# A change to a kernel

A Trainium2 kernel in raw Bass. Each change is traced through the code before it is run; then its result is given, and at the end why.

## The inputs

The reference program's inputs, by name, type and shape:

~~~text
x: float32 [8192, 128]
adj: float32 [8192, 8192]
L0_gnn_gcn_w: float32 [128, 128]
L0_gnn_gcn_b: float32 [128]
L0_gnn_ln_g: float32 [128]
L0_gnn_ln_b: float32 [128]
L0_gnn_w_in: float32 [128, 512]
L0_gnn_conv_w: float32 [256, 4]
L0_gnn_conv_b: float32 [256]
L0_gnn_w_xp: float32 [256, 40]
L0_gnn_w_dt: float32 [8, 256]
L0_gnn_b_dt: float32 [256]
L0_gnn_A_log: float32 [256, 16]
L0_gnn_D_skip: float32 [256]
L0_gnn_w_out: float32 [256, 128]
L0_ffn_W_ih: float32 [512, 128]
L0_ffn_W_hh: float32 [512, 128]
L0_ffn_b_ih: float32 [512]
L0_ffn_b_hh: float32 [512]
L0_ffn_W_lin: float32 [2, 128]
L0_ffn_b_lin: float32 [2]
L0_ffn_fw_att: float32 [1, 128]
L0_ffn_bw_att: float32 [1, 128]
~~~

## The kernel

This version passes the check below. Parts that the changes do not touch are left out, as marked.

~~~python
from contextlib import ExitStack
import numpy as np
import concourse.bass as bass
from concourse import mybir
N = 8192
D = 128
P = 128
CH = 512
NC = N // CH
BLK = N // P
PB = 4
PIECES = BLK // PB
# ... lines 13 to 15 left out
DIRECT = NC - 3
DI = 256
HV = DI // P
DS = 16
TAPS = 4
HALO = TAPS - 1
# ... lines 22 to 24 left out
SEG = 32
WARM = 32
NSEG = N // SEG
SPC = CH // SEG
HS = NSEG // 2
BG = 2
# ... lines 31 to 40 left out
VSIZE = dict(gcn_b=1, ln_g=1, ln_b=1, conv_b=HV, conv_w=HV * TAPS, b_dt=HV, d_skip=HV, fw=1, bw=1,
             a_log=HV * DS, w_lin=2, b_lin=2)
VOFF, _o = {}, 0
for _n, _s in VSIZE.items():
    VOFF[_n] = _o
    _o += _s
VTOT = _o
# ... lines 48 to 53 stand in the diff
POST_STEPS = sum(s[2] == "post" for s in SHARED)
def shared_index(step, k, pre, post):
    if isinstance(k, int):
        before = PRE_STEPS * (min(k, NC + 1) - 1) + POST_STEPS * max(0, k - 3)
    else:
        before = (PRE_STEPS + POST_STEPS) * k - (PRE_STEPS + 3 * POST_STEPS)
    names = [s[0] for s in SHARED if (pre and s[2] == "pre") or (post and s[2] == "post")]
    return before + names.index(step)
# ... lines 62 to 70 left out
def wait(eng, sem, value):
    if not (isinstance(value, int) and value <= 0):
        eng.wait_ge(sem, value)
# ... lines 74 to 83 left out
def build(nc, adj_t, x_rows, x_t, weights, vectors, lstm_bias, out_t):
# ... lines 85 to 88 left out
    xl_dram = nc.dram_tensor("xl_scratch", (NC, P, CH), F32, kind="Internal").ap()
    ctx = ExitStack()
    with ctx:
        def sb(name, shape, dt=F32):
            return ctx.enter_context(nc.sbuf_tensor(name, shape, dt))
        def sem(name):
            return ctx.enter_context(nc.semaphore(name))
        xh = sb("xh", [P, (SEG + 1) * NSEG])
        xn = xh[:, 0:N].rearrange("p (b d) -> p b d", d=D)
        hs = xh[:, :].rearrange("p (t s) -> p t s", s=NSEG)
        ring = sb("ring", [P, RING * PB * CH])
        xls = ring[:, :].rearrange("p (c t) -> p c t", c=NC)
# ... lines 101 to 105 left out
        ones_w = sb("ones_w", [P, P])
# ... lines 107 to 112 left out
        c_two = sb("c_two", [P, CH])
# ... lines 114 to 116 left out
        flag = sb("flag", [1, 1], I32)
        WORK = 29 * 1024 + 128
        work = sb("work", [P, WORK])
        at = [0]
        def carve(n):
            a = at[0]
            at[0] += n
            assert at[0] <= WORK, at[0]
            return work[:, a:a + n]
        def halves(ap):
            return ap.rearrange("p (h t) -> p h t", h=HV)
        W2 = HV * CH
# ... lines 129 to 151 stand in the diff
            return ap.rearrange("p h (t s) -> p h s t", s=SPC)
        sq_rows = work[:, 0:GB * D].rearrange("p (b d) -> p b d", d=D)
        stat = work[:, 4096:4096 + 4 * BLK].rearrange("p (k b) -> p k b", k=4)
# ... lines 155 to 162 stand in the diff
        c_st = tg_c[:, NSEG:2 * NSEG]
# ... lines 164 to 170 stand in the diff
        passes = carve(1)
        wlin = carve(P)
        tie = carve(1)
# ... lines 174 to 184 stand in the diff
            o = WOFF[name]
            return w_sb[:, o + lo:o + (WSIZE[name] if hi is None else hi)]
        def V(name, i=0):
            return v_sb[:, VOFF[name] + i:VOFF[name] + i + 1]
        bank = [ctx.enter_context(nc.psum_tensor(f"bank{i}", [P, CH], F32)) for i in range(8)]
        mixed, shared = bank[0], bank[2]
        da = [bank[1][:, :], bank[7][:, :]]
        y_bank = [bank[0], bank[6]]
        ident = xh[:, CH:CH + P]
        c_sb = [xh[:, (2 + i) * CH:(3 + i) * CH] for i in range(2)]
        b_bank = [bank[3], bank[4]]
# ... lines 196 to 208 stand in the diff
        c_row_in = [sem(f"c_row_in{i}") for i in range(2)]
        c_stored = sem("c_stored")
        row_sum, row_mean, row_centred, row_sq = sems("row_sum row_mean row_centred row_sq")
        row_var, row_ln, row_rstd, xn_ready = sems("row_var row_ln row_rstd xn_ready")
        adj_used, mixed_copied = sems("adj_used mixed_copied")
        shared_written, shared_read = sems("shared_written shared_read")
        squared, ln_ready, rstd_ready, h_ready = sems("squared ln_ready rstd_ready h_ready")
        cen_ready, pool_hc_done = sems("cen_ready pool_hc_done")
        halo_ready, tap_ready, tap_done, u_ready, sz_ready = sems("halo_ready tap_ready tap_done u_ready sz_ready")
        high_ready, r1_ready, mid_rounded, mid_ready, low_ready = sems("high_ready r1_ready mid_rounded mid_ready low_ready")
        pos_dt, exp_dt, one_dt, log_dt = sems("pos_dt exp_dt one_dt log_dt")
        less_dt = sem("less_dt")
        rem_dt, sum_dt, dt_ready, dtu_ready = sems("rem_dt sum_dt dt_ready dtu_ready")
        b_ready, c_ready, da_ready, dbu_done = sems("b_ready c_ready da_ready dbu_done")
        scan_done, state_saved, hc_done, y_added = sems("scan_done state_saved hc_done y_added")
        c_copied, y_summed, ident_ready = sems("c_copied y_summed ident_ready")
        skip_ready, y_skip, y_ready = sems("skip_ready y_skip y_ready")
        y_half_sum, y_half, last_hc = sems("y_half_sum y_half last_hc")
        x1_stored, psq_ready, prstd_ready = sems("x1_stored psq_ready prstd_ready")
        xl_ready, xl_stored, xls_in = sems("xl_ready xl_stored xls_in")
        lstm_init, guess_ready, gates_ready = sems("lstm_init guess_ready gates_ready")
        out_gate_ready, sg_ready, ig_fc_ready = sems("out_gate_ready sg_ready ig_fc_ready")
        cell_ready, tc_ready, hid_ready = sems("cell_ready tc_ready hid_ready")
        agree_ready, agree_sum, flag_ready = sems("agree_ready agree_sum flag_ready")
        flag_seen, check_step = sems("flag_seen check_step")
        logit_ready, wsel_ready, cum_ready, h2_ready = sems("logit_ready wsel_ready cum_ready h2_ready")
        a_ready, e_ready, fin_ready, inc_ready = sems("a_ready e_ready fin_ready inc_ready")
        total_ready, k_ready, x1_in, out_ready, out_done = sems("total_ready k_ready x1_in out_ready out_done")
# ... lines 237 to 251 left out
        def make_xl(eng, ops, k):
            eng.wait_ge(prstd_ready, k - 2)
            if isinstance(k, int) and k - 3 >= DIRECT:
                dest = xls[:, k - 3, :]
                eng.wait_ge(adj_used, PIECES * NC)
            else:
                dest = xlc
                wait(eng, xl_stored, 16 * (k - 3))
# ... lines 260 to 266 stand in the diff
                cols = slice(g * GB * D, (g + 1) * GB * D)
# ... lines 268 to 285 stand in the diff
                        if isinstance(k, int) and k == 0:
                            if j + 1 < XG:
                                load_x(j + 1)
                            if j == PIECES - 1:
# ... lines 290 to 295 stand in the diff
            sp.wait_ge(x1_stored, 16 * NC)
            sp.wait_ge(xl_ready, NC)
            sp.dma_start(x1_all, x1_dram.rearrange("c p t -> p c t")).then_inc(x1_in, 16)
            for i in range(NC):
                sp.wait_ge(out_ready, i + 1)
                sp.dma_start(out_t[i], final[:, i, :]).then_inc(out_done, 16)
            sp.wait_ge(out_done, 16 * NC)
        @block.tensor
        def _(pe):
            def fold_bias():
                pe.wait_ge(fold_ready, 6)
                pe.wait_ge(bias_loaded, 16)
                nc.tensor.matmul(shared[:, :], less_first[:, :], W("w_ih"), start=True, stop=False)
                nc.tensor.matmul(shared[:, :], first_row[:, :], bias_rows, start=False, stop=True).then_inc(folded, 1)
                pe.wait_ge(w_ih_ready, 1)
            def step(k, par, adj, pre, scan, post):
                if isinstance(k, int) and k == 1:
                    pe.wait_ge(consts_in, 32)
                    pe.wait_ge(consts_ready, 1)
# ... lines 315 to 317 left out
                def shared_step(name, k=k, pre=pre, post=post):
                    i = shared_index(name, k, pre, post)
                    wait(pe, shared_read, i)
# ... lines 321 to 329 left out
                    elif name in ("xc0", "xc1", "z0", "z1"):
                        b = ("xc0", "xc1", "z0", "z1").index(name)
                        pe.wait_ge(h_ready, k)
                        ins = [(W("w_in", b * P, (b + 1) * P), ht)]
                    elif name == "dbc":
                        pe.wait_ge(u_ready, k)
                        out = shared[0:XPW, :]
                        ins = [(W("w_xp", h * XPW, (h + 1) * XPW), u[1 - par][:, h, :]) for h in range(HV)]
                    elif name in ("dt0", "dt1"):
                        h = int(name[2])
# ... lines 340 to 345 stand in the diff
                    elif name == "pcen":
                        ins = [(cen_w[:, :], x1c)]
                    else:
                        pe.wait_ge(psq_ready, k - 2)
                        ins = [(mean_w[:, :], psq)]
                    for n, (a, b) in enumerate(ins):
                        if name == "out" and k == NC + 2:
                            pe.wait_ge(y_half, n + 1)
                        last = nc.tensor.matmul(out, a, b, start=(n == 0), stop=(n == len(ins) - 1))
                    last.then_inc(shared_written, 1)
# ... lines 356 to 358 left out
                def spread_c(n):
# ... lines 360 to 366 left out
                    elif n >= 2:
                        wait(pe, hc_done, hc_count(cs, n - 2, False))
# ... lines 369 to 371 left out
                def spread_b(s):
                    if s < DS - 2 and scan:
                        wait(pe, dbu_done, DS * cs + (s + 1))
                        spread(b_bank, b_ready, s + 2, s)
                    if s >= DS - 2 and pre:
# ... lines 377 to 382 left out
                        wait(pe, dbu_done, DS * (k - 1) + (n - 1))
# ... lines 384 to 388 left out
                def state_sum(n, c):
# ... lines 390 to 395 left out
                    else:
                        wait_hc(pe, c, n)
                    for h in range(HV):
# ... lines 399 to 404 stand in the diff
                        if now is not None and slot == now + part and (pre if stage == "pre" else post):
                            if name != "pvar" or not pvar_late(k):
                                shared_step(name)
                if pvar_late(k - 1):
                    shared_step("pvar", k - 1, True, True)
                for s in range(16):
                    if scan and not drains(k) and s >= 1:
                        spread_c(s - 1)
                    if drains(k):
# ... lines 414 to 419 stand in the diff
                            wait(pe, mixed_copied, k)
                        r = s % RING
                        if not scan:
                            if isinstance(k, int) and k == 0 and s * PB % GB == 0:
                                pe.wait_ge(xn_ready, s * PB // GB + 1)
                        pe.wait_ge(adj_in[r], 16 * (PIECES // RING) * k + 16 * (s // RING + 1))
                        for b in range(PB):
                            if b == PB // 2:
                                mid_slot(s)
                            j = s * PB + b
                            a = ring[:, (r * PB + b) * CH:(r * PB + b + 1) * CH]
                            last = nc.tensor.matmul(mixed[:, :], xn[:, j, :], a, start=(j == 0), stop=(j == BLK - 1))
# ... lines 432 to 437 stand in the diff
                            state_sum(s - 2, cs)
                if scan and not drains(k):
                    spread_c(DS - 1)
            iterations(step)
# ... lines 442 to 448 stand in the diff
            pe.reg_mov(go_on, 1)
            def inputs(t, b):
                return xls[:, b * (NC // 2):(b + 1) * (NC // 2), bass.ds(t * SPC, SPC)]
            def input_part(t, tau_par, b, alone=False):
                for q in range(3):
                    last = nc.tensor.matmul(cell_gates[b][tau_par][:, q * HS:(q + 1) * HS], W("w_ih", q * D, (q + 1) * D),
# ... lines 455 to 474 stand in the diff
            def two_steps(t, done, first, last_pair, from_zero=False, earlier=None):
# ... lines 476 to 482 stand in the diff
                            input_part(t + e + 1, 1 - e, b)
            def run_steps(begin, done, from_zero=False, earlier=None):
                two_steps(begin, done, True, False, from_zero, earlier)
# ... lines 486 to 496 stand in the diff
            pe.wait_ge(guess_ready, 1)
            with pe.While(lambda: pe.snap(go_on)):
                pn = pe.snap(pass_no)
                run_steps(0, 2 * SEG * pn + 2 * WARM, earlier=SEG * pn)
# ... lines 501 to 507 stand in the diff
                pe.sem_inc(flag_seen, 1)
                pe.reg_load(go_on, flag[0:1, 0:1])
                pe.reg_add(pass_no, pass_no, 1)
        @block.scalar
        def _(act):
            act.dma_start(bias_rows, lstm_bias).then_inc(bias_loaded, 16)
            act.preload_act_table_set(LN_EXP)
            act.wait_ge(consts_ready, 1)
            for g in range(XG):
# ... lines 517 to 522 left out
                nc.scalar.activation(stat[:, 2, blk], stat[:, 1, blk], ACT.Ln,
                                     bias=eps[:, :], scale=1.0 / D).then_inc(row_ln, 1)
# ... lines 525 to 529 left out
            nc.scalar.activation(a_neg[:, :], v_sb[:, o:o + HV * DS], ACT.Exp).then_inc(init_done, 1)
            def step(k, par, adj, pre, scan, post):
                cs, q = k - 2, 1 - par
                def written(name):
                    act.wait_ge(shared_written, shared_index(name, k, pre, post) + 1)
                def pre_part(s):
                    if s == 0:
                        written("gcn")
                        nc.scalar.activation(ht, shared[:, :], ACT.Relu, bias=V("gcn_b")).then_inc(shared_read, 1)
                    if s == 1:
                        written("cen")
                        nc.scalar.activation(sq, shared[:, :], ACT.Square).then_inc(squared, 1)
                        nc.scalar.activation(ht, shared[:, :], ACT.Copy).then_inc(shared_read, 1)
                    if s == 2:
                        written("var")
                        wait(act, xl_ready, k - 3)
                        nc.scalar.activation(rs, shared[:, :], ACT.Ln, bias=eps[:, :]).then_inc(ln_ready, 1)
                        act.wait_ge(ln_ready, k)
                        nc.scalar.activation(shared[:, :], rs, ACT.Exp, scale=-0.5).then_inc(rstd_ready, 1)
                    if s == 3:
                        act.wait_ge(shared_read, shared_index("var", k, pre, post) + 1)
                        nc.scalar.activation(ht, ht, ACT.Identity, bias=V("ln_b"), scale=V("ln_g")).then_inc(h_ready, 1)
                    def tap(i, dest):
                        for h in range(HV):
                            if i == 0:
                                last = nc.scalar.activation(dest[:, h, :], xc[q][:, h, i:i + CH], ACT.Identity,
                                                            bias=V("conv_b", h), scale=V("conv_w", h * TAPS + i))
                            else:
                                last = nc.scalar.activation(dest[:, h, :], xc[q][:, h, i:i + CH], ACT.Copy,
# ... lines 559 to 592 left out
                    if s == 10:
                        for h in range(HV):
                            written(f"dt{h}")
                            nc.scalar.activation(wa[:, h, :], shared[:, :], ACT.Relu, bias=V("b_dt", h)).then_inc(pos_dt, 1)
                            nc.scalar.activation(wb[:, h, :], shared[:, :], ACT.Abs, bias=V("b_dt", h)).then_inc(shared_read, 1)
                    if s == 11:
                        act.wait_ge(shared_read, shared_index("dt1", k, pre, post) + 1)
# ... lines 600 to 606 left out
                    if s == 12:
                        act.wait_ge(r1_ready, k)
                        nc.scalar.activation(bc_mid[:, :], r1[0:PARTS * BC, :], ACT.Copy).then_inc(mid_rounded, 1)
                        act.wait_ge(mid_rounded, k)
                        nc.scalar.activation(bc_parts[q][BC:2 * BC, :], bc_mid[BC:2 * BC, :], ACT.Copy).then_inc(mid_ready, 1)
                def post_part(s):
                    if s == 0:
                        for h in range(HV):
                            last = nc.scalar.activation(yv[:, h, :], u[q][:, h, :], ACT.Copy, scale=V("d_skip", h))
                        last.then_inc(skip_ready, 1)
                    if s == 13:
                        act.wait_ge(shared_read, shared_index("out", k, pre, post) + 1)
                        act.dma_start(x1_dram[k - 3], x1c).then_inc(x1_stored, 16)
                        wait(act, xl_ready, k - 3)
                        written("pcen")
                        nc.scalar.activation(psq, shared[:, :], ACT.Square).then_inc(psq_ready, 1)
                        nc.scalar.activation(xd, shared[:, :], ACT.Copy).then_inc(shared_read, 1)
                    if s == 14 and not pvar_late(k):
                        post_deviation(k, pre, post)
                def post_deviation(k, pre, post, parts=(0, 1)):
                    i = shared_index("pvar", k, pre, post)
                    if 0 in parts:
                        act.wait_ge(shared_written, i + 1)
                        nc.scalar.activation(prs, shared[:, :], ACT.Ln, bias=eps[:, :]).then_inc(shared_read, 1)
                    if 1 in parts:
                        act.wait_ge(shared_read, i + 1)
                        nc.scalar.activation(prs, prs, ACT.Exp, scale=-0.5).then_inc(prstd_ready, 1)
                def copy_c(n):
                    act.wait_ge(c_ready, c_spreads(cs, n))
# ... lines 636 to 641 stand in the diff
                    act.wait_ge(c_stored, 16 * (cs + 1))
                    wait(act, pool_hc_done, hc_count(cs, n, True) - 2)
                    act.dma_start(c_rows[b], c_dram[cs, n:n + 1, :].broadcast_to([P, CH])).then_inc(c_row_in[b], 16)
                def save_state(c, n):
                    act.wait_ge(scan_done, HV * DS * c + HV * (n + 1))
                    nc.scalar.activation(hstate[:, HV * n:HV * n + HV], hb[n % 2][:, :, CH - 1],
                                         ACT.Copy).then_inc(state_saved, 1)
                for s in range(16):
                    if scan and s >= 1 and drains(k):
                        copy_c(s - 1)
                    if pre and s == 0:
                        act.wait_ge(adj_used, PIECES * k)
                        nc.scalar.activation(m1, mixed[:, :], ACT.Copy).then_inc(mixed_copied, 1)
                    if k == 1 and s == 0:
                        act.wait_ge(folded, 1)
                        nc.scalar.activation(W("w_ih"), shared[:, :], ACT.Copy).then_inc(w_ih_ready, 1)
                    if s == 0 and pvar_late(k - 1):
                        post_deviation(k - 1, True, True, (0,))
                    if scan:
                        if s == 0:
                            act.wait_ge(dt_ready, cs + 1)
                        for h in range(HV):
                            wait(act, scan_done, HV * DS * cs + (HV * (s - 1) + h + 1))
                            nc.scalar.activation(da[h], dt[par][:, h, :], ACT.Exp,
                                                 scale=a_neg[:, h * DS + s:h * DS + s + 1]).then_inc(da_ready, 1)
                        if s > 0:
# ... lines 668 to 673 stand in the diff
                        load_c(C_LOAD[s])
                    if pre:
# ... lines 676 to 681 stand in the diff
            act.preload_act_table_set("sigmoid_and_others")
            act.wait_ge(lstm_init, 2)
            pass_no = act.alloc_register("act_pass")
# ... lines 685 to 716 stand in the diff
                act.sem_inc(flag_seen, 1)
                act.reg_load(go_on, flag[0:1, 0:1])
                act.reg_add(pass_no, pass_no, 1)
        @block.gpsimd
        def _(pool):
            nc.gpsimd.memset(cen_w[:, :], -1.0 / D).then_inc(cen_ready, 1)
            pool.wait_ge(cen_ready, 1)
            nc.gpsimd.affine_select(out=cen_w[:, :], in_=cen_w[:, :], compare_op=ALU.not_equal, fill=1.0 - 1.0 / D, base=0,
# ... lines 725 to 743 left out
            def step(k, par, adj, pre, scan, post):
                cs, q = k - 2, 1 - par
                def add_tap(s):
                    i = s - 4
                    pool.wait_ge(tap_ready, TAPS * (k - 1) + (i + 1))
                    if i > 1:
                        pool.wait_ge(tap_done, HALO * (k - 1) + (i - 1))
# ... lines 751 to 776 left out
                def make_dtu():
                    pool.wait_ge(dt_ready, k)
                    nc.gpsimd.tensor_tensor(out=dtu[q], in0=dt[q], in1=u[q], op=ALU.mult).then_inc(dtu_ready, 1)
                def post_part(s):
                    if s == 0 and not drains(k):
                        pool.wait_ge(y_added, (DS - 1) * (k - 2))
                        pool.wait_ge(skip_ready, k - 2)
                        nc.gpsimd.tensor_tensor(out=yv, in0=yv, in1=acc, op=ALU.add).then_inc(y_skip, 1)
# ... lines 785 to 787 left out
                def gate_y():
                    pool.wait_ge(y_skip, k - 2)
                    pool.wait_ge(sz_ready, k - 2)
                    nc.gpsimd.tensor_tensor(out=by_step(yp), in0=by_token(yv), in1=by_token(sz[q]), op=ALU.mult).then_inc(y_ready, 1)
# ... lines 792 to 799 left out
                def make_hc(n):
# ... lines 801 to 803 left out
                    else:
# ... lines 805 to 807 left out
                        c = c_rows[b]
                    pool.wait_ge(scan_done, HV * DS * cs + HV * (n + 1))
                    if drains(k):
                        if n < 2:
                            pool.wait_ge(y_added, (DS - 1) * (NC - 2))
                        wait(pool, y_summed, DS * (cs - (NC - 2)) + (n - 1))
                    elif n >= 2:
                        pool.wait_ge(y_added, (DS - 1) * cs + max(n - 2, 1))
                    else:
# ... lines 817 to 825 stand in the diff
                    pool.wait_ge(ident_ready, 1)
                    nc.gpsimd.affine_select(out=ident, in_=ident, compare_op=ALU.not_equal, fill=1.0, base=0,
                                            pattern=[[-1, P]], channel_multiplier=1).then_inc(ident_ready, 1)
                if drains(k) and pvar_late(k - 1):
                    make_xl(pool, nc.gpsimd, k - 1)
                for s in range(16):
                    if post and s == 0:
# ... lines 833 to 839 left out
                    if post and drains(k) and k < NC + 2 and s == (2 if k == NC else 3):
                        gate_y()
                    if pre and drains(k) and planned(k, s, "pre") == 13:
# ... lines 843 to 848 left out
                    if pre and not drains(k) and s == 13:
# ... lines 850 to 854 left out
                if post and drains(k) and k < NC + 2:
# ... lines 856 to 863 left out
            with pool.While(lambda: pool.snap(go_on)):
                pn = pool.snap(pass_no)
# ... lines 866 to 876 left out
        def _(dve):
# ... lines 878 to 913 left out
            def step(k, par, adj, pre, scan, post):
# ... lines 915 to 930 left out
                def finish_y():
# ... lines 932 to 935 left out
                    else:
                        dve.wait_ge(y_summed, DS * (k - NC))
                        for h in range(HV):
                            last = nc.vector.tensor_tensor(out=yv[:, h, :], in0=yv[:, h, :], in1=y_bank[h][:, :], op=ALU.add)
# ... lines 940 to 987 left out
                for s in range(16):
# ... lines 989 to 998 left out
                    for h in range(HV):
                        dve.wait_ge(da_ready, HV * DS * cs + (HV * s + h + 1))
                        if h == 0:
                            dve.wait_ge(dbu_done, DS * cs + s + 1)
                            wait(dve, state_saved, DS * cs + (s - 1))
                            wait_hc(dve, cs, s - 2)
                        nc.vector.tensor_tensor_scan(hb[s % 2][:, h, :], da[h], dbu[s % 2][:, h, :],
                                                     hstate[:, HV * s + h:HV * s + h + 1],
                                                     ALU.mult, ALU.add).then_inc(scan_done, 1)
# ... lines 1008 to 1019 left out
            def cell_step(t, done, between=None):
                for b in range(2):
                    seg = slice(b * HS, (b + 1) * HS)
                    dve.wait_ge(sg_ready, done + b + 1)
                    nc.vector.tensor_tensor(out=ig_fc[b].rearrange("p (k s) -> p k s", k=2),
                                            in0=sg[b][:, 0:2 * HS].rearrange("p (k s) -> p k s", k=2),
                                            in1=tg_c_half[:, b], op=ALU.mult).then_inc(ig_fc_ready, 1)
                    dve.wait_ge(ig_fc_ready, done + b + 1)
                    nc.vector.tensor_tensor(out=c_st[:, seg], in0=ig_fc[b][:, 0:HS], in1=ig_fc[b][:, HS:2 * HS],
                                            op=ALU.add).then_inc(cell_ready, 1)
                    if between is not None:
                        between[2 * b]()
                    dve.wait_ge(tc_ready, done + b + 1)
                    nc.vector.tensor_tensor(out=hs[:, t + 1, seg], in0=sg[b][:, 2 * HS:3 * HS], in1=tc[b],
                                            op=ALU.mult).then_inc(hid_ready, 1)
                    if between is not None:
                        between[2 * b + 1]()
            with dve.Fori(SEG - WARM, SEG) as t:
                cell_step(t, 2 * t - 2 * (SEG - WARM))
            dve.wait_ge(hid_ready, 2 * WARM)
            nc.vector.tensor_copy(hs[:, 0, 1:NSEG], hs[:, SEG, 0:NSEG - 1])
# ... lines 1041 to 1046 stand in the diff
                pn = dve.snap(pass_no)
                hid_base = 2 * SEG * pn + 2 * WARM
                done = SEG * pn
                def select(u, q):
                    dve.wait_ge(logit_ready, done + u + 1)
                    nc.vector.scalar_tensor_tensor(out=wsel[q], in0=l_bank[q][:, 0:NSEG], scalar=tie, in1=hs[:, u + 1, :],
                                                   op0=ALU.is_gt, op1=ALU.mult).then_inc(wsel_ready, 1)
                def accumulate(u, q):
                    dve.wait_ge(wsel_ready, done + u + 3)
                    nc.vector.tensor_tensor(out=cum[q], in0=cum[1 - q], in1=wsel[q], op=ALU.add).then_inc(cum_ready, 1)
                def own_term(u, q):
                    cols = bass.ds(u * SPC, SPC)
                    dve.wait_ge(a_ready, done + u + 3)
                    nc.vector.scalar_tensor_tensor(out=final[:, :, cols], in0=by_chunk_seg(wsel[q]), scalar=negfw,
                                                   in1=final[:, :, cols], op0=ALU.mult, op1=ALU.add).then_inc(e_ready, 1)
                def sum_term(u, q):
                    cols = bass.ds(u * SPC, SPC)
                    dve.wait_ge(e_ready, done + u + 1)
                    dve.wait_ge(cum_ready, SEG * pn + pn + u + 2)
# ... lines 1066 to 1069 left out
                base = checks * pn + links_before
                k = [0]
                def then(ins):
                    k[0] += 1
                    ins.then_inc(check_step, 1)
                    dve.wait_ge(check_step, base + k[0])
                nc.vector.memset(cum[1], 0.0).then_inc(cum_ready, 1)
# ... lines 1077 to 1083 left out
                dve.wait_ge(hid_ready, hid_base + 2 * SEG)
                E = NSEG - 1
                nc.vector.tensor_tensor(out=diff[:, E:2 * E], in0=c_st[:, 0:E], in1=c_in[:, 1:NSEG], op=ALU.subtract)
                then(nc.vector.tensor_tensor(out=diff[:, 0:E], in0=hs[:, SEG, 0:E], in1=hs[:, 0, 1:NSEG], op=ALU.subtract))
                then(nc.vector.tensor_tensor(out=diff, in0=diff, in1=diff, op=ALU.mult))
                nc.vector.tensor_tensor(out=diff[:, E:2 * E], in0=diff[:, E:2 * E], in1=c_tol, op=ALU.is_le)
                then(nc.vector.tensor_scalar(diff[:, 0:E], diff[:, 0:E], TOL * TOL, None, ALU.is_le))
                nc.vector.reduce_sum(agree, diff, axis=AX.X).then_inc(agree_ready, 1)
                nc.vector.tensor_copy(hs[:, 0, 1:NSEG], hs[:, SEG, 0:E])
                then(nc.vector.tensor_scalar(passes, passes, 1.0, None, ALU.add))
                nc.vector.tensor_scalar(alive, passes, float(NSEG), None, ALU.is_lt)
# ... lines 1095 to 1101 stand in the diff
                        part()
                nc.vector.tensor_tensor_scan(inc[:, 1:1 + NSEG], cum[1], cum[1], inc[:, 0:1], ALU.add,
                                             ALU.bypass).then_inc(inc_ready, 1)
                dve.wait_ge(inc_ready, pn + 1)
                nc.vector.tensor_tensor(out=bw_total, in0=inc[:, NSEG:1 + NSEG], in1=V("bw"), op=ALU.mult).then_inc(total_ready, 1)
                dve.wait_ge(total_ready, pn + 1)
                nc.vector.tensor_scalar(k_seg, inc[:, 0:NSEG], fwbw, bw_total, ALU.mult, ALU.add).then_inc(k_ready, 1)
                dve.wait_ge(k_ready, pn + 1)
                dve.wait_ge(fin_ready, SEG * pn + SEG)
                dve.wait_ge(flag_ready, pn + 1)
# ... lines 1112 to 1156 left out
~~~

## The check

Each version is built for the chip and then run in the instruction-level simulator with its race detector on. The run must end, and the outputs must be finite and agree with the reference within bounds. A version can fail by a data race, a semaphore race, a deadlock, NaN or inf, wrong values, a read of memory that it has not written, or a refusal by the build. The simulator fills memory that was never written with NaN and refuses most reads of bytes that still belong to an earlier tile. The race detector takes semaphore waits and drains, with what follows from them, as order. Queue order serves between TensorE's matmuls and transposes, except in the row-tile case below; on another engine it does not order a compute instruction's write after an earlier compute instruction's read, whatever the distance. It also counts as data races, when nothing orders them, two engines on one PSUM bank and 32-partition quadrant, reads included; two matmuls from different row tiles of one tiling mode into one bank and quadrant; and two Pool instructions in which different Q7 cores both read or both write the same 16 partitions, the cores being counted from each operand's start partition. A wait on an engine's compute instruction covers its earlier compute instructions. Most reads of SBUF or PSUM bytes last written under another tensor's name are refused, padding included.

## Change 1, to the kernel above

~~~diff
--- before.py
+++ after.py
@@ -48,6 +48,7 @@
 SHARED = [("gcn", 0.5, "pre"), ("cen", 1, "pre"), ("var", 2, "pre"), ("xc0", 4, "pre"), ("xc1", 4.5, "pre"),
           ("z0", 5.5, "pre"), ("z1", 6.5, "pre"), ("dbc", 9, "pre"), ("dt0", 10, "pre"), ("dt1", 10.5, "pre"),
           ("out", 11.5, "post"), ("pcen", 12.5, "post"), ("pvar", 13.5, "post")]
+O_SHARED = 9
 POOL_HC = (1, 3, 8, 10)
 C_LOAD = {0: 1, 2: 3, 6: 8, 8: 10}
 PRE_STEPS = sum(s[2] == "pre" for s in SHARED)
@@ -129,23 +130,26 @@
         dbu = [halves(carve(W2)) for _ in range(2)]
         hb = [halves(carve(W2)) for _ in range(2)]
         hc = [halves(carve(W2)) for _ in range(2)]
-        xc = [halves(carve(HV * (HALO + CH + 1))) for _ in range(2)]
         u = [halves(carve(W2)) for _ in range(2)]
         sz = [halves(carve(W2)) for _ in range(2)]
-        dt = [halves(carve(W2)) for _ in range(2)]
-        dtu = [halves(carve(W2)) for _ in range(2)]
+        dt, dtu = [None, halves(carve(W2))], [None, halves(carve(W2))]
+        yv = halves(carve(W2))
+        yp = halves(carve(W2))
+        sq, rs = carve(CH), carve(CH)
+        xt = [carve(CH) for _ in range(2)]
+        late_only = at[0]
+        x1c, xd = carve(CH), carve(CH)
+        xlc = carve(CH)
+        c_rows = [carve(CH), c_two[:, :]]
+        scanned = at[0]
+        dt[0], dtu[0] = halves(carve(W2)), halves(carve(W2))
         acc = halves(carve(W2))
-        yv = halves(carve(W2))
         pre_only = at[0]
         wa, wb, wc, wd = (halves(carve(W2)) for _ in range(4))
-        m1, ht, sq, rs = (carve(CH) for _ in range(4))
+        m1, ht = (carve(CH) for _ in range(2))
         dbc, r1 = carve(CH), carve(CH)
-        xt = [carve(CH) for _ in range(2)]
-        x1c, xd = carve(CH), carve(CH)
+        xc = [halves(carve(HV * (HALO + CH + 1))) for _ in range(2)]
         psq, prs = sq, rs
-        yp = halves(carve(W2))
-        xlc = carve(CH)
-        c_rows = [carve(CH), c_two[:, :]]
         def by_token(ap):
             return ap.rearrange("p h (s t) -> p h s t", s=SPC)
         def by_step(ap):
@@ -155,8 +159,13 @@
         at[0] = 0
         x1_all = carve(N).rearrange("p (c t) -> p c t", c=NC)
         final = carve(N).rearrange("p (c t) -> p c t", c=NC)
-        assert at[0] <= pre_only
-        at[0] = pre_only
+        assert at[0] <= late_only
+        at[0] = late_only
+        wsel = [carve(NSEG) for _ in range(2)]
+        cum = [carve(NSEG) for _ in range(2)]
+        diff = carve(2 * NSEG)[:, 0:2 * (NSEG - 1)]
+        h2 = [carve(NSEG) for _ in range(2)]
+        assert at[0] == scanned
         c_in = carve(NSEG)
         tg_c = carve(2 * NSEG)
         tg_c_half = tg_c.rearrange("p (k b s) -> p b k s", k=2, b=2)
@@ -164,7 +173,6 @@
         sg = [carve(3 * HS) for _ in range(2)]
         ig_fc = [carve(2 * HS) for _ in range(2)]
         tc = [carve(HS) for _ in range(2)]
-        diff = carve(2 * (NSEG - 1))
         c_tol = carve(NSEG - 1)
         agree = carve(1)
         alive = carve(1)
@@ -174,11 +182,11 @@
         bw_total = carve(1)
         negfw = carve(1)
         fwbw = carve(1)
-        wsel = [carve(NSEG) for _ in range(2)]
-        cum = [carve(NSEG) for _ in range(2)]
-        h2 = [carve(NSEG) for _ in range(2)]
         inc = carve(1 + NSEG)
-        k_seg = carve(NSEG)
+        assert at[0] <= pre_only
+        k_seg = c_two[:, 0:NSEG]
+        at[0] = pre_only
+        o_in = [carve(N // BG).rearrange("p (c t) -> p c t", c=NC // BG) for _ in range(BG)]
         def by_chunk_seg(ap):
             return ap.rearrange("p (c s) -> p c s", s=SPC)
         def W(name, lo=0, hi=None):
@@ -196,13 +204,15 @@
         c_bank = [bank[5], bank[6]]
         cell_gates = [[bank[0], bank[1]], [bank[2], bank[3]]]
         out_gate = [bank[4], bank[5]]
-        count_ps = bank[4]
         l_bank = [bank[6], bank[7]]
+        count_ps = bank[6][:, NSEG:NSEG + 1]
+        o_bank = [bank[2]] * O_SHARED + [bank[i] for i in (7, 1, 3, 7, 6, 7, 6)]
         def sems(names):
             return [sem(n) for n in names.split()]
         consts_in, bias_loaded = sems("consts_in bias_loaded")
         consts_ready, sel_ready, init_done, fold_ready = sems("consts_ready sel_ready init_done fold_ready")
-        folded, w_ih_ready, xl_one = sems("folded w_ih_ready xl_one")
+        folded, w_ih_ready, xl_one, xl_last, ones_stored = sems("folded w_ih_ready xl_one xl_last ones_stored")
+        o_made, o_saved, o_read, o_placed = sems("o_made o_saved o_read o_placed")
         x_in = [sem(f"x_in{i}") for i in range(XG)]
         adj_in = [sem(f"adj_in{i}") for i in range(RING)]
         xt_in = [sem(f"xt_in{i}") for i in range(2)]
@@ -260,7 +270,7 @@
             ops.tensor_tensor(out=dest, in0=xd, in1=prs, op=ALU.mult).then_inc(xl_ready, 1)
             if isinstance(k, int) and k - 3 >= DIRECT:
                 eng.wait_ge(xl_ready, k - 2)
-                ops.memset(xls[0:1, k - 3, :], 1.0).then_inc(xl_one, 1)
+                ops.memset(xls[0:1, k - 3, :], 1.0).then_inc(xl_last if k == NC + 2 else xl_one, 1)
         @block.sync
         def _(sp):
             def load_x(g):
@@ -268,18 +278,22 @@
                 sp.dma_start(xh[:, cols], x_rows[:, cols]).then_inc(x_in[g], 16)
             load_x(0)
             def step(k, par, adj, pre, scan, post):
+                if k == 2:
+                    sp.wait_ge(consts_ready, 1)
+                    sp.dma_start(xl_dram[0:DIRECT, 0, :].rearrange("c (r d) -> c r d", d=P),
+                                 ones_w[0:DIRECT, :].unsqueeze(1).broadcast_to([DIRECT, CH // P, P])).then_inc(ones_stored, 16)
                 if post:
                     wait(sp, x1_stored, 16 * (k - 4))
                     sp.dma_start(xt[1 - par], x_t[k - 3]).then_inc(xt_in[1 - par], 16)
                 if isinstance(k, int) and k == NC:
                     sp.wait_ge(xl_ready, k - 3)
-                    sp.dma_start(xl_dram[k - 4], xlc).then_inc(xl_stored, 16)
+                    sp.dma_start(xl_dram[k - 4, 1:P, :], xlc[1:P, :]).then_inc(xl_stored, 16)
                 if adj:
                     for j in range(PIECES):
                         r = j % RING
                         if j == 6 and not (isinstance(k, int) and k < 4):
                             sp.wait_ge(xl_ready, k - 3)
-                            sp.dma_start(xl_dram[k - 4], xlc).then_inc(xl_stored, 16)
+                            sp.dma_start(xl_dram[k - 4, 1:P, :], xlc[1:P, :]).then_inc(xl_stored, 16)
                         wait(sp, adj_used, PIECES * k + (j - RING + 1))
                         sp.dma_start(ring[:, r * PB * CH:(r + 1) * PB * CH],
                                      adj_t[k, :, j * PB * CH:(j + 1) * PB * CH]).then_inc(adj_in[r], 16)
@@ -290,6 +304,7 @@
                                 sp.dma_start(w_sb[:, :], weights).then_inc(consts_in, 16)
                                 sp.dma_start(v_sb[:, :], vectors).then_inc(consts_in, 16)
             iterations(step)
+            sp.wait_ge(ones_stored, 16)
             sp.wait_ge(adj_used, PIECES * NC)
             sp.wait_ge(xl_stored, 16 * DIRECT)
             sp.dma_start(xls[:, 0:DIRECT, :], xl_dram[0:DIRECT].rearrange("c p t -> p c t")).then_inc(xls_in, 16)
@@ -340,6 +355,8 @@
                         o = WOFF["w_dt"] + h * P
                         ins = [(w_sb[0:XPW, o:o + P], dbc[0:XPW, :])]
                     elif name == "out":
+                        if k == NC + 1:
+                            pe.wait_ge(o_saved, O_SHARED)
                         if k < NC + 2:
                             pe.wait_ge(y_ready, k - 2)
                         ins = [(W("w_out", h * D, (h + 1) * D), yp[:, h, :]) for h in range(HV)]
@@ -399,6 +416,19 @@
                         last = nc.tensor.matmul(y_bank[h][:, :], ident, hc[n % 2][:, h, :], start=(n == 0),
                                                 stop=(n == DS - 1))
                     last.then_inc(y_summed, 1)
+                def o_input(c):
+                    if c < O_SHARED:
+                        pe.wait_ge(xls_in, 16)
+                        pe.wait_ge(shared_read, shared_index("out", k, pre, post))
+                        wait(pe, o_saved, c)
+                    else:
+                        if c >= DIRECT:
+                            pe.wait_ge(xl_one, c - DIRECT + 1)
+                        if c < O_SHARED + 2:
+                            pe.wait_ge(scan_done, HV * DS * NC)
+                        if c >= O_SHARED + 3:
+                            pe.wait_ge(o_saved, c - 2)
+                    nc.tensor.matmul(o_bank[c][:, :], W("w_ih", 3 * D, 4 * D), xls[:, c, :], start=True, stop=True).then_inc(o_made, 1)
                 def shared_steps(s, part):
                     for name, slot, stage in SHARED:
                         now = planned(k, s, stage)
@@ -414,6 +444,15 @@
                         spread_b(s)
                         if scan:
                             spread_c(s)
+                    if k == NC + 2 and s == 0:
+                        o_input(O_SHARED)
+                    if k == NC + 2 and s == 2:
+                        o_input(O_SHARED + 1)
+                        o_input(O_SHARED + 2)
+                    if k == NC + 2 and s == 12:
+                        o_input(O_SHARED + 3)
+                    if k == NC + 2 and s == 14:
+                        o_input(O_SHARED + 4)
                     shared_steps(s, 0)
                     if adj:
                         if s == 0:
@@ -432,6 +471,8 @@
                         last.then_inc(adj_used, 1)
                     else:
                         mid_slot(s)
+                        if k == NC + 1 and 2 <= s < 2 + O_SHARED:
+                            o_input(s - 2)
                         if s < 2 and drains(k - 1):
                             state_sum(DS - 2 + s, cs - 1)
                         if scan and s >= 2:
@@ -442,7 +483,6 @@
             pe.wait_ge(lstm_init, 2)
             pe.wait_ge(w_ih_ready, 1)
             pe.wait_ge(xls_in, 16)
-            pe.wait_ge(xl_one, 1)
             pass_no = pe.alloc_register("pe_pass")
             go_on = pe.alloc_register("pe_go")
             pe.reg_mov(pass_no, 0)
@@ -455,20 +495,27 @@
                                             inputs(t, b), start=(q == 0), stop=alone and q == 2, skip_group_check=True)
                 if alone:
                     last.then_inc(gates_ready, 1)
-            def out_part(t, b, alone=False):
-                last = nc.tensor.matmul(out_gate[b][:, 0:HS], W("w_ih", 3 * D, 4 * D), inputs(t, b), start=True, stop=alone)
-                if not alone:
-                    last = nc.tensor.matmul(out_gate[b][:, 0:HS], W("w_hh", 3 * D, 4 * D), hs[:, t, b * HS:(b + 1) * HS],
-                                            start=False, stop=True)
-                last.then_inc(out_gate_ready, 1)
-            def hidden_part(t, tau_par, b, done):
-                wait(pe, hid_ready, done)
+            def o_alone(t, b):
+                nc.tensor.matmul(out_gate[b][:, 0:HS], W("w_ih", 3 * D, 4 * D), inputs(t, b), start=True,
+                                 stop=True).then_inc(out_gate_ready, 1)
+            def out_part(t, b, placed):
+                pe.wait_ge(o_placed, placed)
+                nc.tensor.matmul(out_gate[b][:, 0:HS], W("w_hh", 3 * D, 4 * D), hs[:, t, b * HS:(b + 1) * HS],
+                                 start=False, stop=True, skip_group_check=True).then_inc(out_gate_ready, 1)
+            def o_late(c):
+                if c < NC - 1:
+                    pe.wait_ge(xl_one, c - DIRECT + 1)
+                pe.wait_ge(o_saved, c - 1)
+                nc.tensor.matmul(o_bank[c][:, :], W("w_ih", 3 * D, 4 * D), xls[:, c, :], start=True, stop=True).then_inc(o_made, 1)
+            def hidden_part(t, tau_par, b, done, first=False):
+                if not first:
+                    pe.wait_ge(hid_ready, done)
                 for q in range(3):
                     last = nc.tensor.matmul(cell_gates[b][tau_par][:, q * HS:(q + 1) * HS], W("w_hh", q * D, (q + 1) * D),
                                             hs[:, t, b * HS:(b + 1) * HS],
                                             start=False, stop=(q == 2), skip_group_check=True)
                 last.then_inc(gates_ready, 1)
-                out_part(t, b)
+                out_part(t, b, done)
             def logits(u, q, earlier):
                 pe.wait_ge(wsel_ready, earlier + u + 1)
                 nc.tensor.matmul(l_bank[q][:, 0:NSEG], wlin, hs[:, u + 1, :], start=True, stop=True).then_inc(logit_ready, 1)
@@ -476,7 +523,7 @@
                 for e in range(2):
                     for b in range(2):
                         if not (from_zero and e == 0):
-                            hidden_part(t + e, e, b, 0 if first and e == 0 else done + 2 * (t + e) + (b - 1))
+                            hidden_part(t + e, e, b, done + 2 * (t + e) + (b - 1), first and e == 0)
                         if earlier is not None and b == 1 and not (first and e == 0):
                             logits(t + (e - 1), 1 - e, earlier)
                         if not (last_pair and e == 1):
@@ -486,11 +533,18 @@
                 with pe.Fori(begin + 2, SEG - 3, 2) as t:
                     two_steps(t, done, False, False, False, earlier)
                 two_steps(SEG - 2, done, False, True, False, earlier)
+            pe.wait_ge(o_saved, O_SHARED + 3)
             for b in range(2):
-                if b == 1:
-                    pe.wait_ge(xl_one, 1 + NC - DIRECT)
-                input_part(SEG - WARM, 0, b, True)
-                out_part(SEG - WARM, b, True)
+                if b == 0:
+                    input_part(SEG - WARM, 0, b, True)
+                    o_alone(SEG - WARM, b)
+                    o_late(NC - 2)
+                else:
+                    pe.wait_ge(xl_one, NC - DIRECT - 1)
+                    pe.wait_ge(xl_last, 1)
+                    input_part(SEG - WARM, 0, b, True)
+                    o_alone(SEG - WARM, b)
+                    o_late(NC - 1)
             run_steps(SEG - WARM, -2 * (SEG - WARM), from_zero=True)
             for b in range(2):
                 input_part(0, 0, b)
@@ -501,7 +555,7 @@
                 pe.wait_ge(hid_ready, 2 * SEG * pn + 2 * (WARM + SEG))
                 logits(SEG - 1, 1, SEG * pn)
                 pe.wait_ge(agree_ready, pn + 1)
-                nc.tensor.matmul(count_ps[:, 0:1], ones_w[:, :], agree, start=True, stop=True).then_inc(agree_sum, 1)
+                nc.tensor.matmul(count_ps, ones_w[:, :], agree, start=True, stop=True).then_inc(agree_sum, 1)
                 for b in range(2):
                     input_part(0, 0, b)
                 pe.wait_ge(flag_ready, pn + 1)
@@ -636,6 +690,12 @@
                     act.wait_ge(adj_used, PIECES * NC)
                     wait_hc(act, cs, n - 2)
                     nc.scalar.activation(c_sb[n % 2], c_bank[0][:, :], ACT.Copy).then_inc(c_copied, 1)
+                def save_o(c):
+                    act.wait_ge(o_made, c + 1)
+                    if c == 0:
+                        act.wait_ge(dtu_ready, NC)
+                        act.wait_ge(c_stored, 16 * NC)
+                    nc.scalar.activation(o_in[c // (NC // BG)][:, c % (NC // BG), :], o_bank[c][:, :], ACT.Copy).then_inc(o_saved, 1)
                 def load_c(n):
                     i = POOL_HC.index(n)
                     b = (len(POOL_HC) * par + i) % 2
@@ -668,6 +728,8 @@
                             save_state(cs, s - 1)
                         elif not (isinstance(k, int) and k == 2):
                             save_state(cs - 1, DS - 1)
+                    if k == NC + 1 and 3 <= s < 3 + O_SHARED:
+                        save_o(s - 3)
                     if s == 0 and pvar_late(k - 1):
                         post_deviation(k - 1, True, True, (1,))
                     if scan and not drains(k) and s in C_LOAD:
@@ -676,6 +738,11 @@
                         pre_part(planned(k, s, "pre"))
                     if post:
                         post_part(planned(k, s, "post"))
+                    if k == NC + 2 and s == 1:
+                        for c in range(O_SHARED, O_SHARED + 3):
+                            save_o(c)
+                    if k == NC + 2 and s in (14, 15):
+                        save_o(O_SHARED + 3 + s - 14)
                 if scan and k == NC:
                     copy_c(DS - 1)
             iterations(step)
@@ -685,32 +752,53 @@
             go_on = act.alloc_register("act_go")
             act.reg_mov(pass_no, 0)
             act.reg_mov(go_on, 1)
-            def cell_step(t, e, done):
+            def save_o_late(c):
+                act.wait_ge(o_made, c + 1)
+                nc.scalar.activation(o_in[1][:, c - NC // BG, :], o_bank[c][:, :], ACT.Copy).then_inc(o_saved, 1)
+            def place_o(t, b):
+                nc.scalar.activation(out_gate[b][:, 0:HS], o_in[b][:, :, bass.ds(t * SPC, SPC)], ACT.Copy).then_inc(o_placed, 1)
+            def cell_step(t, e, done, following, opening=False):
                 for b in range(2):
                     act.wait_ge(gates_ready, done + b + 1)
                     g = cell_gates[b][e]
                     nc.scalar.activation(tg_c_half[:, b, 0, :], g[:, 2 * HS:3 * HS], ACT.Tanh)
                     nc.scalar.activation(sg[b][:, 0:2 * HS], g[:, 0:2 * HS], ACT.Sigmoid).then_inc(sg_ready, 1)
                     act.wait_ge(out_gate_ready, done + b + 1)
-                    nc.scalar.activation(sg[b][:, 2 * HS:3 * HS], out_gate[b][:, 0:HS], ACT.Sigmoid)
+                    nc.scalar.activation(sg[b][:, 2 * HS:3 * HS], out_gate[b][:, 0:HS], ACT.Sigmoid).then_inc(o_read, 1)
+                    if opening:
+                        if b == 1:
+                            save_o_late(NC - 2)
+                            save_o_late(NC - 1)
+                        act.wait_ge(o_saved, NC // BG if b == 0 else NC)
+                    act.wait_ge(o_read, done + b + 1)
+                    place_o(following, b)
                     act.wait_ge(cell_ready, done + b + 1)
                     nc.scalar.activation(tc[b], c_st[:, b * HS:(b + 1) * HS], ACT.Tanh).then_inc(tc_ready, 1)
             def double(u, q, earlier):
                 act.wait_ge(a_ready, earlier + u + 1)
                 nc.scalar.activation(h2[q], hs[:, u + 1, :], ACT.Copy, scale=2.0).then_inc(h2_ready, 1)
-            with act.Fori(SEG - WARM, SEG - 1, 2) as t:
+            assert WARM == SEG
+            cell_step(0, 0, 0, 1, True)
+            cell_step(1, 1, 2, 2)
+            with act.Fori(2, SEG - 3, 2) as t:
                 for e in range(2):
-                    cell_step(t + e, e, 2 * (t + e) - 2 * (SEG - WARM))
+                    cell_step(t + e, e, 2 * (t + e), t + (e + 1))
+            cell_step(SEG - 2, 0, 2 * (SEG - 2), SEG - 1)
+            cell_step(SEG - 1, 1, 2 * (SEG - 1), 0)
             with act.While(lambda: act.snap(go_on)):
                 pn = act.snap(pass_no)
                 base = 2 * SEG * pn + 2 * WARM
-                cell_step(0, 0, base)
-                cell_step(1, 1, base + 2)
+                cell_step(0, 0, base, 1)
+                cell_step(1, 1, base + 2, 2)
                 double(0, 0, SEG * pn)
-                with act.Fori(2, SEG - 1, 2) as t:
+                with act.Fori(2, SEG - 3, 2) as t:
                     for e in range(2):
-                        cell_step(t + e, e, base + 2 * (t + e))
+                        cell_step(t + e, e, base + 2 * (t + e), t + (e + 1))
                         double(t + (e - 1), 1 - e, SEG * pn)
+                for e in range(2):
+                    t = SEG - 2 + e
+                    cell_step(t, e, base + 2 * t, (t + 1) % SEG)
+                    double(t - 1, 1 - e, SEG * pn)
                 act.wait_ge(hid_ready, base + 2 * SEG)
                 double(SEG - 1, 1, SEG * pn)
                 act.wait_ge(flag_ready, pn + 1)
@@ -817,9 +905,6 @@
                         wait(pool, y_added, (DS - 1) * cs + (n - 1))
                     nc.gpsimd.tensor_tensor(out=hc[n % 2], in0=hb[n % 2], in1=c.unsqueeze(1).broadcast_to([P, HV, CH]),
                                             op=ALU.mult).then_inc(pool_hc_done, 1)
-                if isinstance(k, int) and k == NC + 1:
-                    pool.wait_ge(xls_in, 16)
-                    nc.gpsimd.memset(xls[0:1, 0:DIRECT, :], 1.0).then_inc(xl_one, 1)
                 if drains(k) and k == NC:
                     pool.wait_ge(adj_used, PIECES * NC)
                     nc.gpsimd.memset(ident, 0.0).then_inc(ident_ready, 1)
@@ -1041,6 +1126,7 @@
             link(nc.vector.tensor_copy(c_in[:, 1:NSEG], c_st[:, 0:NSEG - 1]))
             nc.vector.tensor_copy(c_st, c_in).then_inc(guess_ready, 1)
             dve.sem_inc(wsel_ready, 2)
+            dve.wait_ge(x1_stored, 16 * NC)
             dve.wait_ge(guess_ready, 1)
             links_before = n[0]
             with dve.While(lambda: dve.snap(go_on)):
@@ -1095,7 +1181,7 @@
                 then(nc.vector.tensor_copy(c_in[:, 1:NSEG], c_st[:, 0:E]))
                 nc.vector.tensor_copy(c_st, c_in)
                 dve.wait_ge(agree_sum, pn + 1)
-                nc.vector.scalar_tensor_tensor(out=flag[:, :], in0=count_ps[0:1, 0:1], scalar=float(2 * E * P),
+                nc.vector.scalar_tensor_tensor(out=flag[:, :], in0=count_ps[0:1, :], scalar=float(2 * E * P),
                                                in1=alive[0:1, :], op0=ALU.is_lt, op1=ALU.mult).then_inc(flag_ready, 1)
                 for last in (SEG - 2, SEG - 1):
                     for part in side(last, last % 2):
~~~

### Trace

1. The hunks, in order.
 - `O_SHARED = 9`.
 - `work` is laid out anew: `late_only`, `scanned`, `pre_only`. `wsel`, `cum`, `diff`, `h2` move over `x1c`..`c_rows[0]`; LSTM state moves over `dt[0]`, `dtu[0]`, `acc`; `k_seg` moves into `c_two`; `o_in` covers `wa` onward.
 - `count_ps` moves to bank 6, column 256; `o_bank` and semaphores `xl_last`, `ones_stored`, `o_*` are new.
 - `make_xl` splits its ones increment.
 - SP writes the ones rows to `xl_dram` and stores only rows 1..127 of `xlc`.
 - PE gains `o_input`, `o_late`, `o_alone`, and an `out_part` that accumulates on placed data.
 - ACT gains `save_o`, `place_o` and a restructured `cell_step`.
 - Pool loses its `xls` memset; DVE gains an `x1_stored` wait.

2. Space, in fp32 columns. `dbu`, `hb`, `hc`, `u`, `sz` take 10240; `dt[1]`, `dtu[1]` reach 12288; `yv`, `yp` 14336; `sq`, `rs` 15360; `xt` 16384 = `late_only`. `x1_all` plus `final` is 16384, so that assert holds. `x1c`, `xd`, `xlc`, `c_rows[0]` reach 18432 = `scanned`; `wsel`, `cum`, `diff`, `h2` are 4 × 512 = 2048, so the equality holds. `dt[0]`, `dtu[0]`, `acc` reach 21504 = `pre_only`. Then 4096 + 1024 + 1024 + 2064 gives 29712, below `WORK` = 29824; `o_in` needs 8192 and ends at 29696. The LSTM items total near 2960 of the 3072 columns allowed.

3. Who still uses the bytes under `o_in`? Chunks 0..7 cover `wa`..`wd`, 8..11 cover `m1`, `ht`, `dbc`, `r1`, and 12..15 lie in `xc`. The first `save_o` waits `dtu_ready` NC and `c_stored` 16*NC. `dtu` follows `dt_ready`, which follows the softplus work in `wa`..`wd`; pre ends at k=16. Chunks 9 and up also follow `scan_done` 512 through PE. The individual readers are partly left out; nothing printed conflicts.

4. Are `wsel`, `cum`, `diff`, `h2` written while `x1c` is being stored? `dve.wait_ge(x1_stored, 16 * NC)` stands before the While loop. `xd` and `xlc` end with `xl_ready`/`xl_stored`, and `c_rows[0]` with the Pool products before the last scans. `final` now covers `yp`, `rs`, `xt`; its writers run after PE passed `xl_last` and DVE produced hidden states, so those reads are over.

5. Does row 0 of `xls` get its ones? SP at k=2 waits `consts_ready` and writes 13 × 4 × 128 values from `ones_w`, then waits `ones_stored` before reading `xl_dram` back. The `xlc` stores touch rows 1..127 only, so the regions are disjoint. Chunks 13, 14, 15 get their memsets at make_xl k = 16, 17, 18: two raise `xl_one`, the last `xl_last`. PE waits 1 for chunk 13, 2 for chunk 14, `xl_last` for 15. The Pool call makes k-1 when `pvar_late(k-1)`; the selection rule is left out, and the split keeps the last, possibly other-engine increment apart.

6. Bank 2 at k=17. `shared_index("out", 17)` = 10*16 + 3*14 = 202. The `pvar` of k=16 has index 10*15 + 3*13 + 12 = 201, so `shared_read` 202 means it was read. Chunk c then waits `o_saved` c, so each copy ends before the next matmul. `out` at k=17 waits `o_saved` 9.

7. Can this lock? Chunk c is issued at s=c+2, saved at s=c+3. At s=10 PE waits `o_saved` 8, given by ACT at s=10 after `save_state(15, 9)`. That needs scan 9, hence hc 7, hence sums up to 5; PE has issued sums up to 7 and B spreads beyond. `out` must be issued after s=10; its nominal slot is 11.5, though `planned` is left out. `xls_in` needs SP to finish k=18, which needs `x1_stored` 224, chunk 13, from k=16. No cycle.

8. Banks at k=18. Chunks 9, 10, 11 use 7, 1, 3. `scan_done` 512 covers the readers of `da` and of `dbu`, hence of `b_bank`. Chunk 12 reuses 7 after `o_saved` 10. Chunk 13 uses bank 6, also `y_bank[1]`; PE passes `y_half` in `out` before s=14 on the nominal slot, so the DVE reads are finished. `o_late(14)` on 7 waits `o_saved` 13 and `o_late(15)` on 6 waits 14: exactly chunks 12 and 13 saved. PE's wait for `o_saved` 12 frees banks 1 and 3 before `input_part`.

9. Does `out_part` add or overwrite? The Trainium skill's PSUM page says that ScalarE writes leave `has_written` alone and a matmul without `first_mm` adds where the bit is set. `o_alone` uses `start=True` on columns 0:128 of banks 4 and 5, setting the bits. Nothing later clears them, because `count_ps` left bank 4. Addition follows.

10. Placement counts. Warm-up t=1, b=0 waits 0+2-1 = 1: first place, following=1. The last warm-up cell places t=0 as numbers 63 and 64; pass 0, t=0 asks 64+0-1 = 63 and 64. A middle case, t=5, b=1, asks 74: 64 earlier plus five steps of two. Each pass ends with `(t + 1) % SEG` = 0, so the next pass also matches. ACT reads the gate, waits `o_read`, then places; PE waits `o_placed`. Bank sharing is ordered both ways.

11. `opening`: b=0 waits `o_saved` 8, already given by ACT itself. b=1 saves 14 and 15; PE issues these after `o_alone`, without needing a place first. No cycle. Later `logits` in banks 6 and 7 follow `o_placed`, hence those saves.

12. `count_ps` in bank 6 with `l_bank[0]`: the count matmul waits `agree_ready`, covering earlier DVE reads; later DVE reads follow the `agree_sum` wait. `start=True` clears bits, not the logits' data. PE waits `flag_ready` before writing that bank again.

13. Operand forms: `place_o` reads [P, 8, 16] and writes [P, 128], both 128 elements; the fp32 PSUM write is legal on ScalarE. Whether the builder demands equal shapes is not settled by printed code; the matmul with `inputs(t, b)` accepts such a pair. Column order is chunk-major on both sides.

14. Forecast: a pass is likeliest. The riskiest access is the matmul adding onto ACT-placed data; `pe.wait_ge(o_placed, placed)` and the `start=True` of `o_alone` close it. The remaining doubt is the shape pair in step 13 and the hidden plan behind steps 7 and 8.

Verdict before the run: it passes the check (chance of passing: 75 in 100).

### Result

The version passed the check. It also gave the right result on a Trainium2 chip.

## Why change 1 passed

A near version failed with a semaphore race:

~~~text
SemaphoreRace: DVE (I-12842) increments semaphore 108:xl_one from 2 to 3 and is not ordered after PE (I-3690)'s wait for it >= 2, which can be met by Pool (I-9235) (incremented it to 2) and also by this update: on hardware the wait may pass after either.
~~~

From that version to this one:

~~~diff
--- before.py
+++ after.py
@@ -212,5 +212,5 @@
         consts_in, bias_loaded = sems("consts_in bias_loaded")
         consts_ready, sel_ready, init_done, fold_ready = sems("consts_ready sel_ready init_done fold_ready")
-        folded, w_ih_ready, xl_one, ones_stored = sems("folded w_ih_ready xl_one ones_stored")
+        folded, w_ih_ready, xl_one, xl_last, ones_stored = sems("folded w_ih_ready xl_one xl_last ones_stored")
         o_made, o_saved, o_read, o_placed = sems("o_made o_saved o_read o_placed")
         x_in = [sem(f"x_in{i}") for i in range(XG)]
@@ -271,5 +271,5 @@
             if isinstance(k, int) and k - 3 >= DIRECT:
                 eng.wait_ge(xl_ready, k - 2)
-                ops.memset(xls[0:1, k - 3, :], 1.0).then_inc(xl_one, 1)
+                ops.memset(xls[0:1, k - 3, :], 1.0).then_inc(xl_last if k == NC + 2 else xl_one, 1)
         @block.sync
         def _(sp):
@@ -504,5 +504,6 @@
                                  start=False, stop=True, skip_group_check=True).then_inc(out_gate_ready, 1)
             def o_late(c):
-                pe.wait_ge(xl_one, c - DIRECT + 1)
+                if c < NC - 1:
+                    pe.wait_ge(xl_one, c - DIRECT + 1)
                 pe.wait_ge(o_saved, c - 1)
                 nc.tensor.matmul(o_bank[c][:, :], W("w_ih", 3 * D, 4 * D), xls[:, c, :], start=True, stop=True).then_inc(o_made, 1)
@@ -540,5 +541,6 @@
                     o_late(NC - 2)
                 else:
-                    pe.wait_ge(xl_one, NC - DIRECT)
+                    pe.wait_ge(xl_one, NC - DIRECT - 1)
+                    pe.wait_ge(xl_last, 1)
                     input_part(SEG - WARM, 0, b, True)
                     o_alone(SEG - WARM, b)
~~~

The tightest place is chunk 14's row of ones. `make_xl` sets it at k = 17 and chunk 15's at k = 18. The near message shows Pool raising `xl_one` to 2 and DVE raising it to 3, so the last two increments came from different engines.

PE I-3690 waits for 2. That is likely `o_late(NC - 2)`, since 14 - 13 + 1 = 2 and the other printed waits there ask for 1 or 3. DVE's `eng.wait_ge(xl_ready, k - 2)` covers Pool's multiply for chunk 14, but not the memset Pool issues after it. So DVE's increment could have supplied the second count while chunk 14's ones were still unwritten.

The line that prevents this is `.then_inc(xl_last if k == NC + 2 else xl_one, 1)`. Now `xl_one` gets only the increments for chunks 13 and 14, so 2 means both landed. Chunk 15 has its own `pe.wait_ge(xl_last, 1)` before `input_part` for b = 1, and `o_late(NC - 1)` follows it on the PE queue.

The rule comes from the message: an update that could also meet a wait must be ordered after that wait or after the increments that the wait counts. The near version on a chip: not run.

The trace in hindsight. The forecast was right. Step 5 decided it: it gives two increments to `xl_one`, one to `xl_last`, and matches PE's waits of 1, 2 and `xl_last`. It calls the last increment only "possibly other-engine" and does not state the race rule; the message supplies DVE and Pool.

Step 12 leans on `flag_ready` for the next write of bank 6; `pe.wait_ge(wsel_ready, earlier + u + 1)` in `logits` is the printed wait tied to `select`, and `side` is left out. Steps 3, 7 and 8 rest partly on left-out readers and `planned`. The result settles step 13's doubt: the builder accepted the `place_o` shapes. It also shows that steps 7 and 8's schedule ends without a reported conflict.

To carry over. When one semaphore counts increments from two engines and a wait asks for fewer than the total, check that the later engine's increment cannot supply the count in place of the earlier one's; ordering after the earlier engine's multiply does not cover the memset behind it.
